# A change to a kernel

A Trainium2 kernel in raw Bass. Each change is traced through the code before it is run; then its result is given, and at the end why.

## The inputs

From the reference program:

~~~python
kernel_name = 'mk_gps_d1_gnn_r8_7035f7'
~~~

The reference program's inputs, by name, type and shape:

~~~text
x: float32 [6250, 256]
src: int32 [100000]
dst: int32 [100000]
edge_type_8: int32 [100000]
L0_gnn_bases: float32 [2, 30, 256, 256]
L0_gnn_coeffs: float32 [2, 8, 30]
L0_gnn_self_loops: float32 [2, 256, 256]
L0_mix_wq: float32 [256, 256]
L0_mix_bq: float32 [256]
L0_mix_wk: float32 [256, 256]
L0_mix_bk: float32 [256]
L0_mix_wv: float32 [256, 256]
L0_mix_bv: float32 [256]
L0_mix_wo: float32 [256, 256]
L0_mix_bo: float32 [256]
L0_ffn_router_w: float32 [32, 256]
L0_ffn_router_b: float32 [32]
L0_ffn_W1: float32 [32, 256, 64]
L0_ffn_b1: float32 [32, 64]
L0_ffn_W2: float32 [32, 64, 256]
L0_ffn_b2: float32 [32, 256]
~~~

## The kernel

This version passes the check below. Parts that the changes do not touch are left out, as marked.

~~~python
from contextlib import ExitStack
import numpy as np
import concourse.bass as bass
from concourse import mybir
F32 = mybir.dt.float32
F32R = mybir.dt.float32r
BF16 = mybir.dt.bfloat16
I32 = mybir.dt.int32
ALU = mybir.AluOpType
ACT = mybir.ActivationFunctionType
AX = mybir.AxisListType
ds = bass.ds
P = 128
N, D = 6250, 256
NB = -(-N // P)
NP = NB * P
LAST = N - (NB - 1) * P
# ... lines 18 to 20 left out
R = 8
NBASE = 30
TPG = 4
NG = -(-NT // TPG)
NTP = NG * TPG
RG = 16
FREE = 2
HALF = 2
# ... lines 29 to 41 stand in the diff
SEEN = {}
def reach(eng, sem, n=1):
    SEEN[sem.name] = SEEN.get(sem.name, 0) + n
    eng.wait_ge(sem, SEEN[sem.name])
class Scope:
    def __init__(self, nc, ctx, tag):
        self.nc, self.ctx, self.tag = nc, ctx, tag
    def sb(self, name, shape, dt=F32):
        return self.ctx.enter_context(self.nc.sbuf_tensor(f"{self.tag}_{name}", shape, dt))
    def ps(self, name, shape, dt=F32):
        return self.ctx.enter_context(self.nc.psum_tensor(f"{self.tag}_{name}", shape, dt))
    def sem(self, name):
        return self.nc.alloc_semaphore(f"{self.tag}_{name}")
class Shared:
    def __init__(self, nc, ctx):
        s = Scope(nc, ctx, "g")
        self.xT = s.sb("xT", [P, H2, NP])
        self.dst = s.sb("dst", [P, NTP])
        self.idx = s.sb("idx", [P, NTP], I32)
        self.bound = s.sb("bound", [1, P], I32)
        self.reuse = s.sb("reuse", [1, NG - RG], I32)
        self.iota = s.sb("iota", [P, P])
        self.ident = s.sb("ident", [P, P])
        self.zero = s.sb("zero", [P, P], BF16)
        self.blockno = s.sb("blockno", [P, NB + 1])
        self.dinv = s.sb("dinv", [P, NB])
        self.nodei = s.sb("nodei", [P, NB], I32)
        self.one = s.sb("one", [P, P], BF16)
# ... lines 70 to 75 stand in the diff
        self.table = [dram(f"table{l}", (NP * R, D), F32) for l in range(2)]
# ... lines 77 to 83 stand in the diff
    for q in range(4):
        at, p = (l * 4 + q) * R, q % 2 * (P // 2)
        eng.dma_start(wr[p + lo:p + hi, q // 2, :].rearrange("p (r o) -> p r o", r=R),
                      by_input(g.wrel[at:at + R, :])[lo:hi, :, :]).then_inc(sem, 16)
WEIGHTS_IN = 16 * 4
def table_rows(g, l, b):
    return g.table[l][ds(b * (P * R), P * R), :].rearrange("(p r) d -> p (r d)", r=R)
def startup(nc, g, a):
    G = 7
    NCH = NB // G
    PIECE = 2048
# ... lines 95 to 97 left out
    WB = 4
# ... lines 99 to 101 left out
    CH = [(lo, lo + 512) for lo in range(0, R * D, 512)]
    NC = len(CH)
    NPAIR = (NB + 1) // 2
    with ExitStack() as ctx:
        s = Scope(nc, ctx, "pre")
# ... lines 107 to 111 left out
        edge = xs[:, 0:2 * G, :].rearrange("p b d -> p (b d)").bitcast(I32)
        dsti, eti, srci, dl = (edge[:, k * NTP:(k + 1) * NTP] for k in range(4))
        before = s.sb("before", [P, NG - 1])
        b128i = s.sb("b128i", [P, 1], I32)
        b128 = s.sb("b128", [P, 1])
        bf = s.sb("bf", [P, 1])
        bi = s.sb("bi", [P, 1], I32)
        iti = s.sb("iti", [P, P], I32)
        bni = s.sb("bni", [P, NB + 1], I32)
        uio = s.sb("uio", [1, NG - RG], I32)
        ush = s.sb("ush", [1, NG - RG], I32)
        idi = s.sb("idi", [P, P], I32)
# ... lines 124 to 126 left out
        rows = s.sb("rows", [P, 2, R * D])
# ... lines 128 to 133 left out
        x_in = [s.sem(f"x_in{c}") for c in range(NCH)]
        x_pad, io, const_ok, e_in = (s.sem(n) for n in ("x_pad", "io", "const_ok", "e_in"))
        var_ok, std_ok, xn_ok, xT_ps, xT_ok = (s.sem(n) for n in ("var_ok", "std_ok", "xn_ok", "xT_ps", "xT_ok"))
        bi_ok, bi_out, bound_in = (s.sem(n) for n in ("bi_ok", "bi_out", "bound_in"))
        cf_in, w_ps, w_sb = (s.sem(n) for n in ("cf_in", "w_ps", "w_sb"))
        wr_in = [s.sem(f"wr_in{k}") for k in range(len(PARTS))]
        bs_in = [s.sem(f"bs_in{k}") for k in range(BUF)]
        w_out = [s.sem(f"w_out{k}") for k in range(WB)]
        whigh_ok, wlow_ok, high_ok, low_ok, chunk_ok, chunk_free = (s.sem(n) for n in (
            "whigh_ok", "wlow_ok", "high_ok", "low_ok", "chunk_ok", "chunk_free"))
        stored = [s.sem(f"stored{k}") for k in range(2)]
        dve_own = g.dve_own
        bases = [a["L0_gnn_bases"][l].rearrange("b (q i) o -> q b (i o)", q=4) for l in range(2)]
        block = ctx.enter_context(nc.Block())
        def chunk_at(b):
            return 1 if b == 1 else (b + 10) // G if b > 1 and (b + 10) % G == 0 and (b + 10) // G < NCH else 0
        def stage(n):
            if n % WB < 2 or n >= NPC:
                return wst[:, n % 2, :]
            at = 4 * G + (n % WB - 2) * (PIECE // D)
            return xs[0:4 * R, at:at + PIECE // D, :].rearrange("p b d -> p (b d)")
        def piece_after(b):
            c, late = divmod(b - EVERY - 1, EVERY)
            return NPC + c if late == 0 and 0 <= c < NPC else None
        @block.sync
        def _(eng):
            def rows_in(c):
                full = G if c < NCH - 1 else G - 1
                eng.dma_start(xs[:, c * G:c * G + full, :],
                              a["x"][c * G * P:(c * G + full) * P, :].rearrange("(b p) d -> p b d", p=P)).then_inc(x_in[c], 16)
                if full < G:
                    eng.dma_start(xs[0:LAST, NB - 1, :], a["x"][(NB - 1) * P:N, :]).then_inc(x_in[c], 16)
            def load(n):
                l, c = divmod(n, NPC)
# ... lines 168 to 176 left out
            for j, (lo, hi) in enumerate(PARTS):
                for k in range(WB):
                    eng.wait_ge(w_out[k], 16 * ((hi + WB - 1 - k) // WB))
                load_weights(eng, g, rows, 0, wr_in[j], lo * PIECE // D, hi * PIECE // D)
# ... lines 181 to 189 left out
        @block.gpsimd
        def _(eng):
            eng.memset(xs[:, NB - 1, :], 0.0).then_inc(x_pad, 1)
            eng.iota(idi[:, :], [[-1, P]], base=0, channel_multiplier=1).then_inc(io, 1)
            eng.iota(iti[:, :], [[1, P]], base=0, channel_multiplier=0).then_inc(io, 1)
            eng.iota(bni[:, :], [[P, NB + 1]], base=0, channel_multiplier=0).then_inc(io, 1)
            eng.iota(b128i[:, :], [[1, 1]], base=0, channel_multiplier=P).then_inc(io, 1)
            eng.iota(uio[:, :], [[1, NG - RG]], base=2, channel_multiplier=0).then_inc(io, 1)
            eng.iota(g.nodei[:, :], [[P, NB]], base=0, channel_multiplier=1).then_inc(io, 1)
            eng.memset(g.one[:, :], -1.0).then_inc(io, 1)
            eng.wait_ge(io, 7)
            nc.gpsimd.affine_select(out=g.notri[:, :], in_=g.one[:, :], compare_op=ALU.is_ge, fill=0.0, base=0,
# ... lines 202 to 206 left out
            eng.dma_start(dl[:, :], a["dst"][P - 1:P, :].to_broadcast([P, NTP])).then_inc(e_in, 16)
# ... lines 208 to 213 left out
        def _(eng):
            V = nc.vector
            def seq(ins):
                ins.then_inc(dve_own, 1)
                reach(eng, dve_own)
            def stats(c):
                eng.wait_ge(x_in[c], 16 if c < NCH - 1 else 32)
# ... lines 221 to 233 left out
            def low_part(b):
# ... lines 235 to 237 left out
                V.tensor_tensor(low[:, b % 2, :, :], g.xT[:, :, b * P:(b + 1) * P], high[:, b % 2, :, :],
                                ALU.subtract).then_inc(low_ok, 1)
            def edges():
# ... lines 241 to 244 left out
                last = dl[:, TPG - 1:(NG - 1) * TPG:TPG]
# ... lines 246 to 252 left out
            V.tensor_scalar(g.ident[:, :], idi[:, :], 0.0, None, ALU.is_equal).then_inc(const_ok, 1)
# ... lines 254 to 261 left out
            for n, (lo, hi) in enumerate(CH):
                eng.wait_ge(whigh_ok, n + 1)
                V.tensor_tensor(wlow[:, :, lo:hi], rows[:, :, lo:hi], whigh[:, :, lo:hi], ALU.subtract).then_inc(wlow_ok, 1)
# ... lines 265 to 320 left out
        def _(eng):
# ... lines 322 to 329 left out
            def weights(n):
                l, c = divmod(n, NPC)
# ... lines 332 to 334 left out
                for q in range(4):
                    i = 4 * n + q
                    eng.wait_ge(w_ps, i + 1)
                    nc.scalar.copy(stage(n)[:, q * 512:(q + 1) * 512], psum[0:4 * R, 6 + i % 2, :]).then_inc(w_sb, 1)
                eng.wait_ge(w_sb, 4 * n + 4)
                eng.dma_start(g.wrel[l * 4 * R:(l + 1) * 4 * R, c * PIECE:(c + 1) * PIECE], stage(n)).then_inc(w_out[k], 16)
            def high_part(b):
                eng.wait_ge(xT_ok, b // 2 + 1)
                nc.scalar.copy(high[:, b % 2, :, :], g.xT[:, :, b * P:(b + 1) * P]).then_inc(high_ok, 1)
            def store(b):
                if b >= 2:
                    eng.wait_ge(stored[b % 2], 16 * (b // 2))
                for n, (lo, hi) in enumerate(CH):
                    eng.wait_ge(chunk_ok, NC * b + n + 1)
                    nc.scalar.copy(rows[:, b % 2, lo:hi], psum[:, n, 0:hi - lo]).then_inc(chunk_free, 1)
                eng.wait_ge(chunk_free, NC * (b + 1))
                eng.dma_start(table_rows(g, 0, b), rows[:, b % 2, :]).then_inc(stored[b % 2], 16)
# ... lines 352 to 359 left out
            for lo, hi in CH:
                nc.scalar.copy(whigh[:, :, lo:hi], rows[:, :, lo:hi]).then_inc(whigh_ok, 1)
            eng.wait_ge(wlow_ok, NC)
            for b in range(NB):
# ... lines 364 to 366 left out
                if piece_after(b) is not None:
# ... lines 368 to 376 left out
class Aggregate:
    def __init__(self, nc, s, g, l):
        self.nc, self.g, self.l = nc, g, l
        self.width = D + 1 if l == 0 else D
        self.ring = s.sb("ring", [P, RG, TPG, ROW])
        self.col = s.sb("col", [P, P])
        self.oh = s.sb("oh", [P, HALF, TPG // HALF, P])
        self.pagg = s.ps("pagg", [P, 2, 512])
        sems = g.agg_sems
        self.pairs = s.sem("pairs")
        self.groups_in, self.gate, self.ring_ok = sems["groups_in"], sems["gate"], sems["ring_ok"]
        self.landed = [s.sem(f"landed{j}") for j in range(RG)]
# ... lines 389 to 391 left out
    def groups_of(self, eng, b):
        return (eng.value_load(self.g.bound[0:1, ds(b, 1)], min_val=0, max_val=NG - 1),
                eng.value_load(self.g.bound[0:1, ds(b + 1, 1)], min_val=0, max_val=NG - 1))
    def count(self, eng, between=None):
        for q in range(NG):
            eng.wait_ge(self.landed[q % RG], 16 * sum(min(TPG, NT - p * TPG) for p in range(q % RG, q + 1, RG)))
            eng.sem_inc(self.groups_in, 1)
            if between:
                between(q)
    def gather(self, eng):
        for q in range(NG):
            if q >= RG and q % FREE == 0:
                last = eng.value_load(self.g.reuse[0:1, q + FREE - 1 - RG:q + FREE - RG], min_val=2, max_val=NG + NB)
                eng.wait_ge(self.pairs, last)
                eng.sem_inc(self.gate, 1)
            for t in range(min(TPG, NT - q * TPG)):
                at = q * TPG + t
                eng.indirect_dma_start(self.ring[:, q % RG, t, 0:D], None, self.g.table[self.l][:, :],
                                       bass.IndirectOffsetOnAxis(ap=self.g.idx[:, at:at + 1], axis=0)
                                       ).then_inc(self.landed[q % RG], 16)
    def begin(self, eng):
        for h in range(HALF):
            eng.sem_inc(self.oh_free[h], 1)
        if self.l == 0:
            eng.sem_inc(self.agg_free, 2)
            for j in range(RG):
                ins = self.nc.vector.memset(self.ring[:, j, :, D:ROW], 1.0)
# ... lines 419 to 422 left out
    def onehots(self, eng, b, seq):
        n = TPG // HALF
        q0, q1 = self.groups_of(eng, b)
        seq(self.nc.vector.tensor_scalar(self.col[:, :], self.g.iota[:, :], self.g.blockno[:, ds(b, 1)], None, ALU.add))
        with eng.Fori(q0, q1 + 1) as q:
            for h in range(HALF):
                take(eng, self.oh_free[h])
                self.nc.vector.tensor_tensor(self.oh[:, h, :, :], self.col[:, :].unsqueeze(1).to_broadcast([P, n, P]),
                                             self.g.dst[:, ds(q * TPG + h * n, n)].unsqueeze(2).to_broadcast([P, n, P]),
                                             ALU.is_equal).then_inc(self.oh_ok[h], 1)
    def sum(self, eng, b, k):
# ... lines 434 to 437 left out
        with eng.Fori(q0, q1 + 1) as q:
            eng.wait_ge(self.groups_in, q + 1)
            for h in range(HALF):
                take(eng, self.oh_ok[h])
                for i in range(n):
                    t = h * n + i
                    mm = nc.tensor.matmul(pagg[:, k, 0:self.width], self.oh[:, h, i, :],
                                          self.ring[:, ds(q & (RG - 1), 1), t, 0:self.width].rearrange("p o n -> p (o n)"),
# ... lines 446 to 448 left out
                    elif i == n - 1:
                        mm.then_inc(self.oh_free[h], 1)
        nc.tensor.matmul(pagg[:, k, 0:2], g.zero[:, :], g.zero[:, 0:2], start=False, stop=True,
                         skip_group_check=True).then_inc(self.agg_ok, 1)
# ... lines 453 to 458 stand in the diff
        rows = s.sb("rows", [P, 2, R * D])
        whigh = s.sb("whigh", [P, H2, R * D], F32R)
        wlow = s.sb("wlow", [P, H2, R * D], F32R)
# ... lines 462 to 477 left out
        zrow = s.sb("zrow", [P, ROW])
        pm = s.ps("pm", [P, W, 512])
        po = s.ps("po", [P, 512])
# ... lines 481 to 483 left out
        wr_in, kv_in, zrow_ok, zeroed = (s.sem(n) for n in ("wr_in", "kv_in", "zrow_ok", "zeroed"))
        xn_ok, xT_ps, high_ok, low_ok, split_ok = (s.sem(n) for n in ("xn_ok", "xT_ps", "high_ok", "low_ok", "split_ok"))
        chunk_ok, chunk_free, half_ok, rows_ok = (s.sem(n) for n in ("chunk_ok", "chunk_free", "half_ok", "rows_ok"))
        p_ok, p_free, kt_ok, er_ok, kf_ok, kv_done = (s.sem(n) for n in (
            "p_ok", "p_free", "kt_ok", "er_ok", "kf_ok", "kv_done"))
        own_ps, own_ok, x1T_ok = (s.sem(n) for n in ("own_ps", "own_ok", "x1T_ok"))
        kept = [s.sem(f"kept{k}") for k in range(2)]
        stored = [s.sem(f"stored{k}") for k in range(2)]
        dve_own = g.dve_own
        row = lambda name: a[name].rearrange("(o d) -> o d", o=1).to_broadcast([P, D])
        mat = lambda name: a[name].rearrange("(h p) d -> p h d", p=P)
# ... lines 495 to 506 stand in the diff
            eng.dma_start(wkv[:, :, D:2 * D], mat("L0_mix_wv")).then_inc(kv_in, 16)
            eng.dma_start(bkv[:, 0:D], row("L0_mix_bk")).then_inc(kv_in, 16)
# ... lines 509 to 515 stand in the diff
        def _(eng):
            agg.gather(eng)
        @block.vector
        def _(eng):
            V = nc.vector
            def seq(ins):
                ins.then_inc(dve_own, 1)
                reach(eng, dve_own)
            def low_part(k):
                reach(eng, high_ok)
                V.tensor_tensor(low[:, k, :, :], x1T[:, k, :, :], high[:, k, :, :],
                                ALU.subtract).then_inc(low_ok, 1)
            def keys(k):
                reach(eng, er_ok)
                V.scalar_tensor_tensor(out=kf[:, k, :], in0=ke[:, k, :], scalar=1.0, in1=kr[:, k, :],
                                       op0=ALU.min, op1=ALU.add).then_inc(kf_ok, 1)
            def finish(b, k):
                reach(eng, agg.agg_ok)
                seq(V.tensor_scalar(dm[:, :], agg.pagg[:, k, D:D + 1], 1.0, None, ALU.max))
                seq(V.reciprocal(g.dinv[:, ds(b, 1)], dm[:, :]))
                reach(eng, own_ok)
                seq(V.scalar_tensor_tensor(out=xn[:, :], in0=agg.pagg[:, k, 0:D], scalar=g.dinv[:, ds(b, 1)],
                                           in1=own[:, :], op0=ALU.mult, op1=ALU.add))
                eng.sem_inc(agg.agg_free, 1)
                V.tensor_scalar(xn[:, :], xn[:, :], 0.0, None, ALU.max).then_inc(xn_ok, 1)
            def front(k):
                reach(eng, p_ok)
                V.tensor_tensor(kt[:, k, :], pk[:, 0:D], bkv[:, 0:D], ALU.add).then_inc(kt_ok, 1)
                V.tensor_tensor(vb[:, k, :, 0:P], pk[:, D:2 * D].rearrange("p (h n) -> p h n", h=H2),
                                bkv[:, D:2 * D].rearrange("p (h n) -> p h n", h=H2), ALU.add).then_inc(p_free, 1)
            def step(b, k, prev):
# ... lines 547 to 554 left out
            eng.sem_inc(p_free, 1)
            agg.begin(eng)
            V.memset(zrow[:, :], 0.0).then_inc(zrow_ok, 1)
            eng.wait_ge(zrow_ok, 1)
            V.memset(zrow[:, D:D + 1].bitcast(I32), SKIP).then_inc(zrow_ok, 1)
# ... lines 560 to 564 left out
            for h in range(H2):
                eng.wait_ge(split_ok, h + 1)
                ins = V.tensor_tensor(wlow[:, h, :], rows[:, h, :], whigh[:, h, :], ALU.subtract)
            ins.then_inc(split_ok, 1)
            eng.wait_ge(kv_in, 80)
            for b in range(NB):
                step(b, b % 2, b > 0)
# ... lines 572 to 574 left out
            for h in range(H2):
                V.tensor_tensor(g.kvn[:, h, 0:P], pkv[:, h * D:h * D + P], mask[:, :], ALU.mult)
                ins = V.tensor_copy(ksum[:, h:h + 1], pkv[:, h * D + P:h * D + P + 1])
            seq(ins)
            for h in range(H2):
                ins = V.tensor_scalar(g.kvn[:, h, P:], mask[:, 0:P:HD], ksum[:, h:h + 1], None, ALU.mult)
            seq(ins)
        @block.tensor
        def _(eng):
            def own(b):
                for h in range(H2):
                    mm = nc.tensor.matmul(po[:, 0:D], g.xT[:, h, b * P:(b + 1) * P], ws[:, h, :], start=(h == 0), stop=(h == H2 - 1))
# ... lines 587 to 592 left out
            def outer(k, last=False):
                reach(eng, kf_ok)
                n = LAST if last else P
                for h in range(H2):
                    mm = nc.tensor.matmul(pkv[:, h * D:h * D + P + 2], kf[0:n, k, h * P:(h + 1) * P], vb[0:n, k, h, :],
                                          start=False, stop=(last and h == H2 - 1), skip_group_check=True)
                if last:
# ... lines 600 to 610 left out
            def turn():
                reach(eng, xn_ok)
                for h in range(H2):
                    mm = nc.tensor.transpose(pT[:, h * P:(h + 1) * P], xn[:, h * P:(h + 1) * P], g.ident[:, :])
                mm.then_inc(xT_ps, 1)
            def step(b, k, prev):
# ... lines 617 to 632 left out
            for b in range(NB):
                step(b, b % 2, b > 0)
            multiply((NB - 1) % 2)
            outer((NB - 1) % 2, last=True)
            eng.sem_inc(agg.groups_in, -NG)
        @block.scalar
        def _(eng):
            def high_part(k):
                reach(eng, kept[k], 16)
                reach(eng, xT_ps)
                nc.scalar.copy(x1T[:, k, :, :], pT[:, 0:D].rearrange("p (h n) -> p h n", h=H2)).then_inc(x1T_ok, 1)
                reach(eng, x1T_ok)
                nc.scalar.copy(high[:, k, :, :], x1T[:, k, :, :]).then_inc(high_ok, 1)
            def keep(b, k):
                eng.dma_start(g.x1T[ds(b * P, P), :], x1T[:, k, :, :].rearrange("p h n -> p (h n)")).then_inc(kept[k], 16)
            def own_part():
                reach(eng, own_ps)
                nc.scalar.copy(own[:, :], po[:, 0:D]).then_inc(own_ok, 1)
            def store(b, k):
                reach(eng, stored[k], 16)
                for n in range(2 * W):
                    reach(eng, chunk_ok)
                    ins = nc.scalar.copy(rows[:, k, n * CW:(n + 1) * CW], pm[:, n % W, 0:CW])
                    if b == NB - 1 and n == W - 1:
                        ins.then_inc(half_ok, 1)
                        reach(eng, half_ok)
                        eng.sem_inc(chunk_free, 1)
                        eng.dma_start(table_rows(g, 1, b)[:, 0:W * CW], rows[:, k, 0:W * CW]).then_inc(stored[k], 16)
# ... lines 661 to 663 left out
                eng.sem_inc(chunk_free, 1)
                lo = W * CW if b == NB - 1 else 0
                eng.dma_start(table_rows(g, 1, b)[:, lo:], rows[:, k, lo:]).then_inc(stored[k], 16)
            def step(b, k, prev):
# ... lines 668 to 680 left out
            eng.sem_inc(chunk_free, W)
            for k in range(2):
                eng.sem_inc(stored[k], 16)
                eng.sem_inc(kept[k], 16)
            eng.wait_ge(wr_in, WEIGHTS_IN)
            for h in range(H2):
                nc.scalar.copy(whigh[:, h, :], rows[:, h, :]).then_inc(split_ok, 1)
            for b in range(NB):
                step(b, b % 2, b > 0)
            store(NB - 1, (NB - 1) % 2)
# ... lines 691 to 697 stand in the diff
        x1T = s.sb("x1T", [P, 2, H2, P])
        ws = s.sb("ws", [P, H2, D])
        xb = s.sb("xb", [P, 2, D])
        xf = s.sb("xf", [P, 2, D])
        on = s.sb("on", [P, 2, D])
        turned = s.sb("turned", [P, 2 * H2, P])
        rw = s.sb("rw", [P, H2, E])
        st = s.sb("st", [P, 8])
        rden = s.sb("rden", [P, 2, D // HD])
# ... lines 707 to 712 stand in the diff
        mx = s.sb("mx", [P, 2, 1])
        wq = s.sb("wq", [P, H2, D])
# ... lines 715 to 721 stand in the diff
        pT = s.ps("pT", [P, 2 * H2, P])
        pq = s.ps("pq", [P, 512])
        pnd = s.ps("pnd", [P, 2, 512])
        po = s.ps("po", [P, 2, 512])
        q_in, load, eps_ok = (s.sem(n) for n in ("q_in", "load", "eps_ok"))
        projected, queried, grown, copied, normed = (s.sem(n) for n in ("projected", "queried", "grown", "copied", "normed"))
        xb_in, x1T_in = ([s.sem(f"{n}{k}") for k in range(2)] for n in ("xb_in", "x1T_in"))
# ... lines 729 to 736 stand in the diff
        @block.sync
        def _(eng):
            eng.dma_start(wq[:, :, :], mat("L0_mix_wq")).then_inc(q_in, 16)
            eng.dma_start(bq[:, :], a["L0_mix_bq"]).then_inc(q_in, 16)
            eng.dma_start(wo[:, :, :], mat("L0_mix_wo")).then_inc(load, 16)
            eng.dma_start(ws[:, :, :], a["L0_gnn_self_loops"][1].rearrange("(h p) o -> p h o", p=P)).then_inc(load, 16)
            eng.dma_start(bo[:, :], a["L0_mix_bo"].rearrange("(o d) -> o d", o=1).to_broadcast([P, D])).then_inc(load, 16)
            eng.dma_start(rb[:, :], a["L0_ffn_router_b"].rearrange("(o d) -> o d", o=1).to_broadcast([P, E])).then_inc(load, 16)
            eng.dma_start(rw[:, :, :], a["L0_ffn_router_w"].rearrange("(h p) e -> p h e", p=P)).then_inc(load, 16)
            agg.count(eng)
# ... lines 747 to 752 stand in the diff
            def seq(ins):
                ins.then_inc(dve_own, 1)
                reach(eng, dve_own)
            def heads(ap):
                return ap.rearrange("p h (c e) -> p h c e", e=HD)
            def step(n, k, there):
                j, total, feature, attended, choice, ranked = 1 - k, there(-1), there(4), there(2), there(-4), there(-6)
                if there(0):
                    agg.onehots(eng, n, seq)
                if attended or total or ranked:
# ... lines 763 to 765 left out
                if choice:
                    mine = r.oh[:, ds((n - 4) * E, E)]
                    V.reciprocal(r.x2[:, ds(n - 4, 1), D + 2:D + 3], sd[:, j, :].unsqueeze(1))
                    ins = V.scalar_tensor_tensor(out=ch[:, 0, :], in0=rb[:, :], scalar=sd[:, j, :], in1=lg[:, j, :],
                                                 op0=ALU.mult, op1=ALU.add)
                if ranked:
                    ins = V.tensor_tensor(ch[:, 2, :], po[:, j, D:D + E], r.oh[:, ds((n - 6) * E, E)], ALU.mult)
                if feature:
                    ins = V.scalar_tensor_tensor(out=qf[:, k, :, :], in0=qe[:, j, :, :], scalar=1.0, in1=qr[:, j, :, :],
                                                 op0=ALU.min, op1=ALU.add)
                if attended:
                    both = pnd[:, j, 0:H2 * (P + C)].rearrange("p (h w) -> p h w", h=H2)
                    ins = V.tensor_scalar(rden[:, 0, :].rearrange("p (h c) -> p h c", h=H2), both[:, :, P:P + C], 1e-6, None, ALU.add)
                if total:
                    reach(eng, agg.agg_ok)
                    reach(eng, xb_in[j], 16)
                    ins = V.tensor_tensor(xb[:, j, :], xb[:, j, :], bo[:, :], ALU.add)
                if choice or ranked or attended or total:
                    seq(ins)
                if ranked:
                    ins = V.tensor_reduce(r.rank[:, ds(n - 6, 1)], ch[:, 2, :], AX.X, ALU.add)
                if choice:
                    ins = V.tensor_reduce(mx[:, 0, :], ch[:, 0, :], AX.X, ALU.max)
                if attended:
                    ins = V.reciprocal(rden[:, 1, :], rden[:, 0, :])
                if total:
                    ins = V.scalar_tensor_tensor(out=xb[:, j, :], in0=agg.pagg[:, j, 0:D], scalar=g.dinv[:, ds(n - 1, 1)],
# ... lines 793 to 798 stand in the diff
                if total:
                    eng.sem_inc(agg.agg_free, 1)
                    x2 = r.x2[:, ds(n - 1, 1), 0:D].rearrange("p o d -> p (o d)")
                    ins = V.tensor_tensor(x2, xb[:, j, :], po[:, j, 0:D], ALU.add)
                if attended:
                    ins = V.tensor_tensor(heads(on[:, k, :].rearrange("p (h w) -> p h w", h=H2)), heads(both[:, :, 0:P]),
                                          rden[:, 1, :].rearrange("p (h c) -> p h c", h=H2).unsqueeze(3)
                                          .to_broadcast([P, H2, C, HD]), ALU.mult)
                if choice or total:
                    seq(ins)
                if choice:
                    ins = V.tensor_reduce(mx[:, 1, :], ch[:, 1, :], AX.X, ALU.min)
                if total:
                    ins = V.bn_stats(st[:, 0:6], x2)
# ... lines 813 to 820 left out
                if choice:
                    ins = V.tensor_tensor(r.acc[:, k, :], r.acc[:, j, :], mine, ALU.add)
                if total:
                    V.tensor_copy(r.x2[:, ds(n - 1, 1), D + 1:D + 3], st[:, 6:8].unsqueeze(1))
                    ins = V.tensor_scalar(xf[:, k, :], x2, st[:, 6:7], None, ALU.subtract)
                if feature or attended or total or choice:
                    ins.then_inc(normed, 1)
            V.memset(r.x2[:, :, D + 3:ROW], 0.0)
            V.tensor_copy(r.x2[:, :, D:D + 1].bitcast(I32), g.nodei[:, :].unsqueeze(2))
# ... lines 830 to 839 stand in the diff
                j, more = 1 - k, there(3)
                if there(0):
                    agg.sum(eng, n, k)
                if there(3) or there(1) or there(-2) or there(-5):
# ... lines 844 to 846 left out
                if there(0):
                    reach(eng, x1T_in[k], 16)
                    for h in range(H2):
                        nc.tensor.matmul(po[:, k, 0:D], turned[:, h, :], wo[:, h, :], start=(h == 0), stop=False)
# ... lines 851 to 857 stand in the diff
                        for h in range(H2):
                            mm = nc.tensor.transpose(pT[:, at + h, :], src[:, j, h * P:(h + 1) * P], g.ident[:, :])
                if not more and (there(0) or there(-5)):
                    mm.then_inc(projected, 1)
                if there(-3):
                    for h in range(H2):
                        mm = nc.tensor.matmul(pq[:, D:D + E], turned[:, H2 + h, :], rw[:, h, :], start=(h == 0), stop=(h == H2 - 1))
# ... lines 865 to 878 left out
            steps(eng, step, RANKS)
            eng.sem_inc(agg.groups_in, -NG)
        @block.scalar
        def _(eng):
            def step(n, k, there):
                reach(eng, queried)
                if there(5):
                    for h in range(H2):
                        nc.scalar.activation(qe[:, k, h, :], pq[:, h * P:(h + 1) * P], ACT.Exp, bias=bq[:, h:h + 1])
                        ins = nc.scalar.activation(qr[:, k, h, :], pq[:, h * P:(h + 1) * P], ACT.Relu, bias=bq[:, h:h + 1])
                if there(-3):
                    nc.scalar.copy(lg[:, k, :], pq[:, D:D + E])
                    var = r.x2[:, ds(n - 3, 1), D + 2:D + 3].rearrange("p o d -> p (o d)")
                    ins = nc.scalar.activation(sd[:, k, :], var, ACT.Sqrt, bias=eps[:, :])
                if there(5) or there(-3):
                    ins.then_inc(grown, 1)
                lo, hi = (0 if there(1) else H2), (2 * H2 if there(-2) else H2)
# ... lines 896 to 902 stand in the diff
                    rows = LAST if n == NB - 1 else P
                    eng.dma_start(xb[0:rows, k, :], a["x"][ds(n * P, rows), :]).then_inc(xb_in[k], 16)
                if there(1):
                    eng.dma_start(x1T[:, 1 - k, :, :].rearrange("p h n -> p (h n)"), g.x1T[ds((n + 1) * P, P), :]).then_inc(x1T_in[1 - k], 16)
# ... lines 907 to 931 stand in the diff
        ws = s.sb("ws", [P, 4, H2 * HID + 1])
        xf = s.sb("xf", [P, 8, D])
        xT = flat[:, XS * ROW:XS * ROW + 2 * D].rearrange("p (k h n) -> p k h n", k=2, h=H2)
        hT = s.sb("hT", [HID + 1, 2, P])
# ... lines 936 to 977 stand in the diff
                                       xb[:, t % XS, 0:D], None, bounds_check=N - 1, oob_is_err=False
                                       ).then_inc(landed[t % XS], 16)
        @block.tensor
        def _(eng):
            def turn(t):
                for h in range(H2):
                    mm = nc.tensor.transpose(pT[:, t % 2, h * P:(h + 1) * P], xf[:, t % 8, h * P:(h + 1) * P], g.ident[:, :])
# ... lines 985 to 988 left out
                                          start=(h == 0), stop=(h == H2 - 1))
                mm.then_inc(h_ps, 1)
            def result(t):
# ... lines 992 to 1002 stand in the diff
                if t % XG == 0 and t < MAXT:
                    of.append(experts_of(eng, t))
                if t >= 6:
# ... lines 1006 to 1008 left out
                if 2 <= t < MAXT + 2:
                    eng.wait_ge(xT_ok, t - 1)
                if t < MAXT:
                    eng.wait_ge(xf_ok, t + 1)
                    turn(t)
                if 2 <= t < MAXT + 2:
# ... lines 1015 to 1017 left out
        @block.vector
        def _(eng):
            V = nc.vector
            def seq(ins):
# ... lines 1022 to 1029 stand in the diff
                V.tensor_scalar(xf[:, t % 8, :], x[:, 0:D], x[:, D + 1:D + 2], x[:, D + 2:D + 3],
                                ALU.subtract, ALU.mult).then_inc(xf_ok, 1)
            def result(t):
                eng.wait_ge(y_ps, t + 1)
# ... lines 1034 to 1062 stand in the diff
                if t + 6 < MAXT:
                    norm(t + 6)
                result(t)
        @block.scalar
        def _(eng):
            def turned(t):
                if t % XG == 0:
# ... lines 1070 to 1072 left out
                nc.scalar.copy(ws[:, t % 4, :].unsqueeze(1), w1[:, ds(of[-1][t % XG], 1), :])
                eng.wait_ge(xT_ps, t + 1)
                nc.scalar.copy(xT[:, t % 2, :, :], pT[:, t % 2, 0:D].rearrange("p (h n) -> p h n", h=H2)).then_inc(xT_ok, 1)
            def hidden(t):
                if t >= 2:
                    eng.wait_ge(y_ps, t - 1)
# ... lines 1079 to 1084 stand in the diff
            of = []
            for t in range(MAXT + 2):
                if t < MAXT:
                    turned(t)
                if t >= 2:
                    hidden(t - 2)
def program(nc, a, out):
    with ExitStack() as ctx:
        SEEN.clear()
        g = Shared(nc, ctx)
        had = nc.snapshot_sems()
        startup(nc, g, a)
        nc.clear_and_free_semaphores(nc.allocated_since(had))
# ... lines 1098 to 1107 stand in the diff
    return np.ascontiguousarray(padded.reshape(NTP, P).T)
def kernel(**inputs):
    import concourse.bacc as bacc
    from concourse.bass_utils import run_bass_kernel_spmd
# ... lines 1112 to 1122 left out
    first = np.zeros((P, E, H2 * HID + 1), np.float32)
    first[:, :, :H2 * HID] = np.asarray(layout.pop("L0_ffn_W1")).reshape(E, H2, P, HID).transpose(2, 0, 1, 3).reshape(P, E, H2 * HID)
    first[:HID, :, H2 * HID] = np.asarray(layout.pop("L0_ffn_b1")).T
    layout["ffn_first"] = first
# ... lines 1127 to 1134 left out
    out = nc.dram_tensor("out", (N, D), F32, kind="ExternalOutput").ap()
# ... lines 1136 to 1138 left out
~~~

## The check

Each version is built for the chip and then run in the instruction-level simulator with its race detector on. The run must end, and the outputs must be finite and agree with the reference within bounds. A version can fail by a data race, a semaphore race, a deadlock, NaN or inf, wrong values, a read of memory that it has not written, or a refusal by the build. The simulator fills memory that was never written with NaN and refuses most reads of bytes that still belong to an earlier tile.

## Change 1, to the kernel above

~~~diff
--- before.py
+++ after.py
@@ -29,13 +29,14 @@
 ROW = D + 4
 SKIP = 1 << 20
 XS, XG = 16, 4
+CAP = 6400
 WARM = 116
 HD = 32
 E, HID = 32, 64
 MAXT = (NP + E * (P - 1)) // P
 EPS = 1e-5
 PAD_DST = 8 * N
-assert MAXT % XS == 0
+assert MAXT % XS == 0 and CAP >= N + P and CAP % (2 * P) == 0
 def take(eng, sem, n=1):
     eng.wait_ge(sem, n)
     eng.sem_inc(sem, -n)
@@ -70,6 +71,7 @@
         self.notri = s.sb("notri", [P, P], BF16)
         self.kvn = s.sb("kvn", [P, H2, P + P // HD])
         self.dve_own, self.scattered = s.sem("dve_own"), s.sem("scattered")
+        self.placed, self.nearly, self.left = s.sem("placed"), s.sem("nearly"), s.sem("left")
         self.agg_sems = {n: s.sem(n) for n in ("groups_in", "gate", "ring_ok", "agg_ok", "agg_free",
                                                *(f"oh_ok{h}" for h in range(HALF)), *(f"oh_free{h}" for h in range(HALF)))}
         dram = lambda name, shape, dt: nc.dram_tensor(name, shape, dt).ap()
@@ -77,7 +79,7 @@
         self.x1T = dram("x1T", (NP, D), F32)
         self.wrel = dram("wrel", (2 * 4 * R, D * D // 4), F32)
         self.bounds = dram("bounds", (P,), I32)
-        self.bucket = dram("bucket", (MAXT * P, ROW), F32)
+        self.bucket = dram("bucket", (E * CAP + P, ROW), F32)
 def by_input(ap):
     return ap.rearrange("r (p o) -> p r o", p=D // 4)
 def load_weights(eng, g, wr, l, sem, lo=0, hi=D // 4):
@@ -453,6 +455,8 @@
 def gnn_first(nc, g, a):
     W = 2
     CW = R * D // (2 * W)
+    FILLS = 8
+    EF = E // FILLS
     with ExitStack() as ctx:
         s = Scope(nc, ctx, "gnn0")
         agg = Aggregate(nc, s, g, 0)
@@ -495,12 +499,13 @@
         block = ctx.enter_context(nc.Block())
         @block.sync
         def _(eng):
-            ZT = MAXT // XS
             def zeros(q):
-                if q % 12 == 6 and q // 12 < XS:
-                    c = q // 12
-                    eng.dma_start(g.bucket[c * ZT * P:(c + 1) * ZT * P, :].rearrange("(t p) d -> p t d", p=P),
-                                  zrow[:, :].unsqueeze(1).to_broadcast([P, ZT, ROW])).then_inc(zeroed, 16)
+                c, at = divmod(q, 20)
+                if at == 6 and c < FILLS:
+                    first = g.bucket[0:E * CAP, :].rearrange("(e c) d -> c e d", c=CAP)[0:P, c * EF:(c + 1) * EF, :]
+                    eng.dma_start(first, zrow[:, :].unsqueeze(1).to_broadcast([P, EF, ROW])).then_inc(zeroed, 16)
+                elif at == 6 and c == FILLS:
+                    eng.dma_start(g.bucket[E * CAP:, :], zrow[:, :]).then_inc(zeroed, 16)
             load_weights(eng, g, rows, 1, wr_in)
             eng.dma_start(ws[:, :, :], a["L0_gnn_self_loops"][0].rearrange("(h p) o -> p h o", p=P)).then_inc(kv_in, 16)
             eng.dma_start(wkv[:, :, 0:D], mat("L0_mix_wk")).then_inc(kv_in, 16)
@@ -509,7 +514,7 @@
             eng.dma_start(bkv[:, D:2 * D], row("L0_mix_bv")).then_inc(kv_in, 16)
             eng.wait_ge(zrow_ok, 2)
             agg.count(eng, zeros)
-            eng.wait_ge(zeroed, 16 * XS)
+            eng.wait_ge(zeroed, 16 * (FILLS + 1))
             eng.wait_ge(kv_in, 80)
             eng.wait_ge(wr_in, WEIGHTS_IN)
         @block.gpsimd
@@ -691,7 +696,7 @@
             for k in range(2):
                 reach(eng, stored[k], 32 if k == (NB - 1) % 2 else 16)
                 reach(eng, kept[k], 16)
-def gnn_second(nc, g, a, r):
+def gnn_second(nc, g, a, r, block):
     with ExitStack() as ctx:
         s = Scope(nc, ctx, "gnn1")
         agg = Aggregate(nc, s, g, 1)
@@ -707,6 +712,8 @@
         eps = s.sb("eps", [P, 1])
         rb = s.sb("rb", [P, E])
         below = s.sb("below", [P, E])
+        two = s.sb("two", [2, 1])
+        ecap = s.sb("ecap", [2, E], BF16)
         lg = s.sb("lg", [P, 2, E])
         sd = s.sb("sd", [P, 2, 1])
         ch = s.sb("ch", [P, 3, E])
@@ -715,7 +722,7 @@
         wo = s.sb("wo", [P, H2, D])
         bo = s.sb("bo", [P, D])
         bq = s.sb("bq", [P, H2])
-        idle = s.sb("idle", [P, 1])
+        idle = s.sb("idle", [P, 2])
         qe = s.sb("qe", [P, 2, H2, P])
         qr = s.sb("qr", [P, 2, H2, P])
         qf = s.sb("qf", [P, 2, H2, P])
@@ -729,8 +736,8 @@
         dve_own = g.dve_own
         FIRST, TURNS, RANKS, END = -5, NB + 2, NB + 4, NB + 5
         C = P // HD
+        SURE = NB - 12
         mat = lambda name: a[name].rearrange("(h p) d -> p h d", p=P)
-        block = ctx.enter_context(nc.Block())
         def steps(eng, step, end):
             for n in range(FIRST, end + 1):
                 step(n, n % 2, lambda lag: 0 <= n + lag < NB)
@@ -747,6 +754,13 @@
         @block.gpsimd
         def _(eng):
             agg.gather(eng)
+            for b in range(NB):
+                if b == 0 or b > SURE:
+                    eng.wait_ge(g.placed, max(b, SURE) + 1)
+                eng.indirect_dma_start(g.bucket[:, :], bass.IndirectOffsetOnAxis(ap=r.posi[:, b:b + 1], axis=0),
+                                       r.x2[:, b, :], None).then_inc(g.scattered, 16)
+                if b == NB - 5:
+                    eng.sem_inc(g.nearly, 1)
         @block.vector
         def _(eng):
             V = nc.vector
@@ -793,6 +807,8 @@
                                                  in1=xb[:, j, :], op0=ALU.mult, op1=ALU.add)
                 if choice or ranked or attended or total:
                     seq(ins)
+                if ranked:
+                    V.tensor_copy(r.posi[:, ds(n - 6, 1)], r.rank[:, ds(n - 6, 1)]).then_inc(g.placed, 1)
                 if choice:
                     ins = V.scalar_tensor_tensor(out=ch[:, 1, :], in0=ch[:, 0, :], scalar=mx[:, 0, :], in1=below[:, :],
                                                  op0=ALU.is_equal, op1=ALU.mult)
@@ -830,10 +846,14 @@
             agg.begin(eng)
             V.memset(eps[:, :], EPS).then_inc(eps_ok, 1)
             V.memset(r.acc[:, :, :], 0.0)
+            seq(V.tensor_scalar(two[:, :], g.ident[0:2, 0:1], float(CAP - 4 * P), float(2 * P), ALU.mult, ALU.add))
+            V.tensor_scalar(ecap[:, :], g.iota[0:2, 0:E], two[:, 0:1], None, ALU.mult)
             seq(V.tensor_scalar(below[:, :], g.iota[:, 0:E], -float(E), None, ALU.add))
             eng.wait_ge(load, 80)
             steps(eng, step, END)
             agg.end(eng)
+            eng.wait_ge(g.placed, NB)
+            eng.sem_inc(g.left, 1)
         @block.tensor
         def _(eng):
             def step(n, k, there):
@@ -851,7 +871,8 @@
                     for h in range(H2):
                         mm = nc.tensor.matmul(po[:, k, 0:D], x1T[:, k, h, :], ws[:, h, :], start=False, stop=(h == H2 - 1))
                 if there(-5):
-                    nc.tensor.matmul(po[:, k, D:D + E], g.one[:, :], r.acc[:, j, :], start=True, stop=False)
+                    nc.tensor.matmul(po[:, k, D:D + E], g.one[0:2, :], ecap[:, :], start=True, stop=False)
+                    nc.tensor.matmul(po[:, k, D:D + E], g.one[:, :], r.acc[:, j, :], start=False, stop=False)
                     mm = nc.tensor.matmul(po[:, k, D:D + E], g.notri[:, :], r.oh[:, ds((n - 5) * E, E)], start=False, stop=True)
                 for lag, src, at in ((1, on, 0), (-2, xf, H2)):
                     if there(lag):
@@ -896,7 +917,7 @@
                 if lo < hi:
                     ins = nc.scalar.copy(turned[:, lo:hi, :], pT[:, lo:hi, :])
                 else:
-                    ins = nc.scalar.copy(idle[:, :], bq[:, 0:1])
+                    ins = nc.scalar.copy(idle[:, 0:1], bq[:, 0:1])
                 if n < TURNS:
                     ins.then_inc(copied, 1)
                 if there(0):
@@ -907,25 +928,28 @@
             eng.wait_ge(q_in, 32)
             eng.wait_ge(eps_ok, 1)
             steps(eng, step, TURNS)
+            nc.scalar.copy(idle[:, 1:2], bq[:, 0:1]).then_inc(g.left, 1)
 class Routed:
     def __init__(self, s):
         self.x2 = s.sb("x2", [P, NB, ROW])
         self.oh = s.sb("oh", [P, NB * E], BF16)
         self.rank = s.sb("rank", [P, NB])
+        self.posi = s.sb("posi", [P, NB], I32)
         self.acc = s.sb("acc", [P, 2, E], BF16)
-def experts(nc, g, a, r, out):
+def experts(nc, g, a, r, out, block):
     with ExitStack() as ctx:
         s = Scope(nc, ctx, "exp")
         less = s.sb("less", [P, E, E])
-        part = s.sb("part", [P, NB * E])
-        tl = s.sb("tl", [1, MAXT, E])
         cnt = s.sb("cnt", [P, 4, E])
         cnti = s.sb("cnti", [P, 2, E], I32)
-        pos = s.sb("pos", [P, 2, NB])
-        posi = s.sb("posi", [P, NB], I32)
-        te = s.sb("te", [1, MAXT])
+        te = s.sb("te", [1, 4, MAXT])
         tei = s.sb("tei", [1, MAXT], I32)
+        rowi = s.sb("rowi", [1, MAXT], I32)
+        step = s.sb("step", [1, 2, E])
+        over = s.sb("over", [1, E])
+        last = s.sb("last", [1, E + 1])
         flat = g.xT[:, :, :].rearrange("p h n -> p (h n)")
+        tl = flat[0:1, 0:3 * MAXT * E].rearrange("p (k t e) -> p k t e", k=3, t=MAXT)
         xb = flat[:, 0:XS * ROW].rearrange("p (t d) -> p t d", d=ROW)
         w1 = s.sb("w1", [P, E, H2 * HID + 1])
         w2 = s.sb("w2", [HID + 1, E, D])
@@ -936,42 +960,35 @@
         psum = s.ps("psum", [P, 8, 512])
         pc = psum
         pT, ph, py = psum[:, 0:2, :], psum[0:HID, 2:4, :], psum[:, 4:6, :]
-        cnt_ps, pos_ok, tiles_ok, ones_ok, nearly = (s.sem(n) for n in ("cnt_ps", "pos_ok", "tiles_ok", "ones_ok", "nearly"))
+        cnt_ps, tiles_ok, ones_ok = (s.sem(n) for n in ("cnt_ps", "tiles_ok", "ones_ok"))
         dve_own, scattered = g.dve_own, g.scattered
         xf_ok, xT_ps, xT_ok, h_ps, h_ok, y_ps, y_ok = (s.sem(n) for n in (
             "xf_ok", "xT_ps", "xT_ok", "h_ps", "h_ok", "y_ps", "y_ok"))
-        x_in = [s.sem(f"x_in{k}") for k in range(XS // XG)]
+        x_in = [s.sem(f"x_in{k}") for k in range(XS)]
         w_in = s.sem("w_in")
         landed = [s.sem(f"landed{k}") for k in range(XS)]
-        block = ctx.enter_context(nc.Block())
-        EARLY = 8
+        values = nc.values_load_multi_w_load_instructions
         def experts_of(eng, t):
-            return nc.values_load_multi_w_load_instructions(
-                tei[0:1, t:t + XG], engines=[eng.engine], min_val=0, max_val=E - 1,
-                skip_runtime_bounds_check_because="a tile's expert is limited to E - 1 when it is made")[1]
+            return values(tei[0:1, t:t + XG], engines=[eng.engine], min_val=0, max_val=E - 1,
+                          skip_runtime_bounds_check_because="a tile's expert is limited to E - 1 when it is made")[1]
         @block.sync
         def _(eng):
+            eng.wait_ge(g.left, 2)
             eng.dma_start(w1[:, :, :], a["ffn_first"]).then_inc(w_in, 16)
             eng.dma_start(w2[:, :, :], a["ffn_second"]).then_inc(w_in, 16)
+            eng.wait_ge(tiles_ok, 1)
             eng.wait_ge(scattered, 16 * NB)
-            for c in range(MAXT // XG):
-                lo = c * XG % XS
-                for u in range(lo, lo + XG):
-                    if c * XG >= XS:
-                        eng.wait_ge(landed[u], 16 * (c * XG // XS))
-                eng.dma_start(xb[:, lo:lo + XG, :], g.bucket[c * XG * P:(c + 1) * XG * P, :].rearrange("(t p) d -> p t d", p=P)
-                              ).then_inc(x_in[c % (XS // XG)], 16)
+            for t in range(MAXT):
+                if t % XG == 0:
+                    at = values(rowi[0:1, t:t + XG], engines=[eng.engine], min_val=0, max_val=E * CAP,
+                                skip_runtime_bounds_check_because="a tile lies in its expert's rows or the spare ones")[1]
+                if t >= XS:
+                    eng.wait_ge(landed[t % XS], 16 * (t // XS))
+                eng.dma_start(xb[:, t % XS, :], g.bucket[ds(at[t % XG], P), :]).then_inc(x_in[t % XS], 16)
             for k in range(XS):
                 eng.wait_ge(landed[k], 16 * (MAXT // XS))
         @block.gpsimd
         def _(eng):
-            for b in range(NB):
-                if b == 0 or b == EARLY:
-                    eng.wait_ge(pos_ok, 1 if b == 0 else 2)
-                eng.indirect_dma_start(g.bucket[:, :], bass.IndirectOffsetOnAxis(ap=posi[:, b:b + 1], axis=0),
-                                       r.x2[:, b, :], None).then_inc(scattered, 16)
-                if b == NB - 5:
-                    eng.sem_inc(nearly, 1)
             for t in range(MAXT):
                 eng.wait_ge(y_ok, t + 1)
                 eng.indirect_dma_start(out[:, :], bass.IndirectOffsetOnAxis(ap=xb[:, t % XS, D:D + 1].bitcast(I32), axis=0),
@@ -992,11 +1009,12 @@
                 nc.tensor.matmul(py[:, t % 2, 0:D], hT[:, t % 2, :],
                                  w2[:, ds(of[t // XG][t % XG], 1), :].rearrange("p o d -> p (o d)"),
                                  start=True, stop=True).then_inc(y_ps, 1)
+            eng.wait_ge(g.left, 2)
             nc.tensor.matmul(pc[:, 4, 0:E], g.one[:, :], r.acc[:, (NB + 3) % 2, :], start=True, stop=True).then_inc(cnt_ps, 1)
             eng.wait_ge(tiles_ok, 1)
             eng.wait_ge(w_in, 32)
             of = []
-            eng.wait_ge(nearly, 1)
+            eng.wait_ge(g.nearly, 1)
             for n in range(WARM):
                 nc.tensor.matmul(psum[:, 6 + n % 2, :], g.one[:, :], r.oh[:, 0:512], start=True, stop=True)
             for t in range(MAXT + 4):
@@ -1022,8 +1040,7 @@
                 ins.then_inc(dve_own, 1)
                 reach(eng, dve_own)
             def norm(t):
-                if t % XG == 0:
-                    eng.wait_ge(x_in[t % XS // XG], 16 * (t // XS + 1))
+                eng.wait_ge(x_in[t % XS], 16 * (t // XS + 1))
                 if t >= 8:
                     eng.wait_ge(xT_ps, t - 7)
                 x = xb[:, t % XS, :]
@@ -1034,29 +1051,39 @@
                 x = xb[:, t % XS, 0:D]
                 V.scalar_tensor_tensor(out=x, in0=py[:, t % 2, 0:D], scalar=0.0, in1=x, op0=ALU.max, op1=ALU.add).then_inc(y_ok, 1)
             row = g.iota[:, 0:E]
+            eng.wait_ge(g.left, 2)
             V.memset(hT[HID:HID + 1, :, :], 1.0).then_inc(ones_ok, 1)
             seq(V.tensor_tensor(less[:, :, :], row.unsqueeze(1).to_broadcast([P, E, E]),
                                 row.unsqueeze(2).to_broadcast([P, E, E]), ALU.is_lt))
             eng.wait_ge(cnt_ps, 1)
             seq(V.tensor_scalar(cnt[:, 0, :], pc[:, 4, 0:E], float(P - 1), None, ALU.add))
             seq(V.tensor_copy(cnti[:, 0, :], cnt[:, 0, :]))
+            V.memset(last[:, E:], float(E * CAP))
+            seq(V.tensor_scalar(over[:, :], cnt[0:1, 0, :], -float(2 * P - 1), 0.0, ALU.add, ALU.max))
+            seq(V.scalar_tensor_tensor(out=last[:, 0:E], in0=g.iota[0:1, 0:E], scalar=float(CAP), in1=over[:, :],
+                                       op0=ALU.mult, op1=ALU.add))
+            V.tensor_tensor(step[:, 1, :], last[:, 1:], last[:, 0:E], ALU.subtract)
             seq(V.tensor_scalar(cnti[:, 1, :], cnti[:, 0, :], 7, None, ALU.logical_shift_right))
             seq(V.tensor_copy(cnt[:, 1, :], cnti[:, 1, :]))
             seq(V.tensor_tensor(less[:, :, :], less[:, :, :], cnt[:, 1, :].unsqueeze(1).to_broadcast([P, E, E]), ALU.mult))
             seq(V.tensor_reduce(cnt[:, 2, :], less[:, :, :], AX.X, ALU.add))
-            seq(V.tensor_scalar(cnt[:, 3, :], cnt[:, 2, :], float(P), None, ALU.mult))
-            by_block = lambda ap, lo, hi: ap[:, lo * E:hi * E].rearrange("p (b e) -> p b e", e=E)
-            for lo, hi in ((0, EARLY), (EARLY, NB)):
-                seq(V.tensor_tensor(by_block(part, lo, hi), by_block(r.oh, lo, hi),
-                                    cnt[:, 3, :].unsqueeze(1).to_broadcast([P, hi - lo, E]), ALU.mult))
-                seq(V.tensor_reduce(pos[:, 0, lo:hi], by_block(part, lo, hi), AX.X, ALU.add))
-                seq(V.tensor_tensor(pos[:, 1, lo:hi], pos[:, 0, lo:hi], r.rank[:, lo:hi], ALU.add))
-                V.tensor_copy(posi[:, lo:hi], pos[:, 1, lo:hi]).then_inc(pos_ok, 1)
             seq(V.tensor_tensor(cnt[:, 0, :], cnt[:, 1, :], cnt[:, 2, :], ALU.add))
-            seq(V.tensor_tensor(tl[:, :, :], cnt[0:1, 0, :].unsqueeze(1).to_broadcast([1, MAXT, E]),
+            V.tensor_scalar(step[:, 0, :], cnt[0:1, 1, :], -float(P), float(CAP), ALU.mult, ALU.add)
+            seq(V.tensor_tensor(tl[:, 0, :, :], cnt[0:1, 0, :].unsqueeze(1).to_broadcast([1, MAXT, E]),
                                 g.iota[0:1, 0:MAXT].unsqueeze(2).to_broadcast([1, MAXT, E]), ALU.is_le))
-            seq(V.tensor_reduce(te[:, :], tl[:, :, :], AX.X, ALU.add))
-            V.tensor_scalar(tei[:, :], te[:, :], float(E - 1), None, ALU.min).then_inc(tiles_ok, 1)
+            for k in range(2):
+                ins = V.tensor_tensor(tl[:, 1 + k, :, :], tl[:, 0, :, :], step[:, k, :].unsqueeze(1).to_broadcast([1, MAXT, E]),
+                                      ALU.mult)
+            seq(ins)
+            for k in range(3):
+                ins = V.tensor_reduce(te[:, k, :], tl[:, k, :, :], AX.X, ALU.add)
+            seq(ins)
+            V.tensor_scalar(tei[:, :], te[:, 0, :], float(E - 1), None, ALU.min)
+            seq(V.scalar_tensor_tensor(out=te[:, 3, :], in0=g.iota[0:1, 0:MAXT], scalar=float(P), in1=te[:, 1, :],
+                                       op0=ALU.mult, op1=ALU.add))
+            seq(V.scalar_tensor_tensor(out=te[:, 1, :], in0=te[:, 2, :], scalar=last[:, 0:1], in1=te[:, 3, :],
+                                       op0=ALU.add, op1=ALU.min))
+            V.tensor_copy(rowi[:, :], te[:, 1, :]).then_inc(tiles_ok, 1)
             for t in range(6):
                 norm(t)
             for t in range(MAXT):
@@ -1079,6 +1106,7 @@
                 eng.wait_ge(h_ps, t + 1)
                 nc.scalar.activation(hT[0:HID, t % 2, :], ph[:, t % 2, 0:P], ACT.Relu,
                                      bias=ws[0:HID, t % 4, H2 * HID:]).then_inc(h_ok, 1)
+            eng.wait_ge(g.left, 2)
             eng.wait_ge(ones_ok, 1)
             eng.wait_ge(tiles_ok, 1)
             eng.wait_ge(w_in, 32)
@@ -1098,10 +1126,9 @@
         nc.all_engine_barrier()
         gnn_first(nc, g, a)
         r = Routed(Scope(nc, ctx, "rt"))
-        gnn_second(nc, g, a, r)
-        nc.clear_and_free_semaphores(nc.allocated_since(had))
-        nc.all_engine_barrier()
-        experts(nc, g, a, r, out)
+        with nc.Block() as block:
+            gnn_second(nc, g, a, r, block)
+            experts(nc, g, a, r, out, block)
 def by_partition(edges, fill):
     padded = np.full((NTP * P,), fill, edges.dtype)
     padded[:NE] = edges
~~~

### Trace

1. Hunks in order.
- Constants: `CAP = 6400`, with an assert.
- `Shared`: semaphores `placed`, `nearly`, `left`; `bucket` becomes `E * CAP + P` rows.
- `gnn_first`: zero fills become 8 strided DMAs plus one for the spare rows; the wait becomes `16 * (FILLS + 1)`.
- `gnn_second`: takes `block`; adds `two`, `ecap`, a wider `idle`, scatters on gpsimd, `posi` written by vector, an `ecap` matmul, and two increments of `left`.
- `experts`: shares the block; `tl` moves into `flat` (`g.xT`); new row arithmetic; one load per tile with a register address; waits on `left`.
- `program`: one Block; the semaphore clear and the barrier between the phases go.

2. Sizes. N = 6250, NB = 49, NP = 6272. MAXT = (6272 + 32·127)//128 = 10336//128 = 80; 80 % 16 = 0. CAP 6400 ≥ 6378 and 6400 % 256 = 0, so the assert holds. Spare rows start at 204800; the bucket has 204928 rows.

3. Zero fills. EF = 4; `first` is rows 0..127 of four experts, shape [128, 4, ROW], matching the broadcast of `zrow`. q = 6, 26, ..., 146 give c = 0..7 and q = 166 gives c = 8. Are there at least 167 groups? The old code needed q = 6 + 12·15 = 186 to issue all 16 fills for its wait of 16·XS, and it passed, so NG > 186. Nine fills meet 144.

4. Which rows are zeroed, and which read? Expert e's rows start at e·CAP, and only its first 128 are zeroed. `ecap` makes the base: `two` on partitions 0 and 1 is ident[0:2, 0] = (1, 0) times (6400−512) plus 256, giving (6144, 256). `ecap` = iota·two, if iota[p, j] = j: 6144·e and 256·e. In BF16, 6144·e = 2048·3e with 3e ≤ 93, exact; 256·e is exact. Their sum is 6400·e.

5. `g.one` is memset to −1.0 in startup. The matmul of `g.one[0:2, :]` with `ecap` then gives −6400·e unless `one` is later changed. The existing count matmul uses `g.one` with `r.acc`, and `cnt = pc + (P−1)` must be a positive count, so either `one` is made positive in left-out lines or `acc` holds negative counts. `notri` is `affine_select` of `one`, whose values are −1 as well. The one-hot `mine` comes from `ch[:, 1]` (is_equal times `below`, where below = iota − 32, negative) reduced by min; the line forming `mine` is left out. Is the sign of `iota` the clue? `col = iota + blockno` compared to `dst` with PAD_DST positive does not settle it. `blockno` comes from b·128.

6. Test the sign further. `rank` = sum of po·oh. Old position = sum(oh·cnt3) + rank, with cnt3 ≥ 0 and po = one·acc + notri·oh. For old rank ≥ 0, with `oh` = +1, po must be ≥ 0, so `one` would be positive. With one = −1 and oh = +1, cnt would be −count+127, which is wrong. With oh = −1, po is positive but rank is negative. So for the passing version `one` must be +1 by then, with oh = +1; the name `notri` and the left-out lines 254 to 261 leave room for rewriting. Another reading: `notri` is made while `one` is −1, as strictly lower minus full, and one·acc includes the current block: acc for b+1 adds `mine` at step b+4, and the matmul at n = b+5 reads acc[:, j], the value written at n−1 with k = j. That is acc including block b. So po = all ones·(acc through b) − notri part, giving count of earlier rows exactly if one = +1 and notri = −1 on its triangle. This explains both the −1 fill and the name, and needs `one` = +1 later. The count read `acc[:, (NB+3) % 2]` agrees with this. So `one` is +1 at use, and the new product is +6400·e.7. `posi`. After `seq` covers the rank reduction (one in-order Vector queue, waited on `dve_own`), the copy increments `placed`. First use n = 6, last n = 54 = END, so `placed` reaches 49. On gpsimd, b = 0 waits for 38 (SURE = 37), which covers b = 0..37; b = 38 waits for 39, and b = 48 for 49. `r.x2` columns for block b are written at n = b+1 and n = b+4, before n = b+6. That closes with the `placed` waits.

8. `po` flags. The new first matmul has `start=True` on columns D..D+E and the `acc` one becomes `start=False`, so one group stays. The 0:D group of that bank was ended by the `stop` line earlier. A K = 2 operand at partition 0, BF16 with BF16, is legal. `ecap` is written before `seq(below)`, and tensor reads it only for n ≥ 5, behind vector's `normed` increments; the exact wait is in left-out lines.

9. Removed barrier: does anything of the second phase still touch freed SBUF or PSUM when the experts start? Sync, tensor, vector and scalar all wait `g.left` ≥ 2. Scalar's increment sits on its last copy. Vector's follows `wait_ge(g.placed, NB)`, and its n = 54 step consumed tensor's last matmul (n = 53). Sync's `agg.count` waited every gather, and gpsimd's remaining scatters use `r.x2` and `r.posi`, which live in the outer scope. No wait on `left` depends on a scatter, so no cycle forms.

10. `tl` takes 7680 floats of `flat` (12544) on partition 0, over `xb` (0..4159) and `xT` (4160..4671). Sync loads `xb` after `tiles_ok`, and scalar writes `xT` after `tiles_ok`; the increment is on the last copy, behind all `tl` reads. The printed second phase has no read of `g.xT`.

11. Row arithmetic. cnt0 = count + 127, over = max(count − 128, 0), last[e] = 6400e + over, last[32] = 204800. te[1] + 128t = 6400e + 128·(tile within e); te[2] + last[0] = last[e]; the minimum is taken. Count 300: starts 0, 128, 172. Count 50: start 0, zeros in rows 50..127 with SKIP. Spare tile: 204800. No read reaches unwritten rows. Each dependent step has a `seq` between, and `step[:, 1]` is followed by several.

12. Loads: t = 0..15 have no slot wait; t = 16 waits landed[0] ≥ 16, t = 79 waits landed[15] ≥ 64. `norm` waits `x_in[t % 16]` ≥ 16(t//16+1). The counts agree. `rowi` is read after `tiles_ok`, and bucket after all 49 scatters.

13. Overlap at the tail: for count 300, rows 172..255 appear in tiles 1 and 2, so `out` receives those nodes twice from two indirect DMAs, with nothing ordering them. Values: both tiles load the untouched bucket, use the same expert and compute the same row, so either order stores equal numbers. Is it a race? Consecutive scatters name `out[:, :]` whole and were already unordered, so a check by access pattern would have refused them before; one that resolves runtime rows could newly object. The printed lines do not decide this.

14. Fills and semaphores. Roughly 130 semaphores are live without the clear, under the 256 on the core, of which some are reserved. `dve_own` lies in `g` and its `SEEN` count continues. Added SBUF is a few hundred bytes, while `part` and `tl` leave the experts. The second set of engine functions in one Block is for the builder; the Trainium skill does not say.

15. Weighing. Addresses, waits and aliases close. The riskiest new access is the doubled write to `out`, harmless in value because the reload from `g.bucket[ds(at[t % XG], P), :]` reads rows nobody changes; SBUF reuse is closed by `eng.wait_ge(g.left, 2)`. The forecast is a pass, with a data race on `out` as the main alternative.

Verdict before the run: it passes the check (chance of passing: 70 in 100).

### Result

The version failed with a data race.

~~~text
RaceCondition: Single-core race (core 0)
WRITE(out) without proper synchronization with prior op WRITE(out) that updates exp_landed0 to 16, but this WRITE only waited on exp_landed0 >= 0. Both are SDMA packets (numbered per (queue, engine) ring, over the whole run, in the order their producers registered them): prior is packet #1619 on SWDGE queue 0 (qPoolDynamic) engine 0; current is packet #1620 on SWDGE queue 0 (qPoolDynamic) engine 0: same ring (engine 0), but no packet from #1619 up to (not including) #1620 carries DMB or WB, and a bit on the later packet itself orders nothing before it. Remedy: DMB or WB on the earlier packet ( [cut]
Prior Instruction I-29866 :  PL DMACopy out=[dt.float32@out_set:[[256, 6250], [1, 256]]] in=[dt.float32@g_xT_set:[[12544, 128], [1, 256]], dt.int32@g_xT_set+256:[[12544, 128], [1, 1]], R[Pool_val_6249_29864]] queue=qPoolDynamic mode=Copy oob_is_err=False cce_op=AluOpType.bypass single_packet=False ant_dge_precooked=False  update:S[exp_landed0]+=16
Current Instruction I-29870 :  PL DMACopy out=[dt.float32@out_set:[[256, 6250], [1, 256]]] in=[dt.float32@g_xT_set+260:[[12544, 128], [1, 256]], dt.int32@g_xT_set+516:[[12544, 128], [1, 1]], R[Pool_val_6249_29868]] queue=qPoolDynamic mode=Copy oob_is_err=False cce_op=AluOpType.bypass single_packet=False ant_dge_precooked=False  update:S[exp_landed1]+=16
~~~

## Trying a fix

Step 13 found it: packets #1619 and #1620 are the scatters of tiles 0 and 1, sharing rows of `out`, and `exp_landed0` was waited only to 0. Overlap never passes the preceding tile, so each scatter must wait for that tile's `landed`; same-ring order does not supply this.

~~~diff
--- before.py
+++ after.py
@@ -992,4 +992,6 @@
             for t in range(MAXT):
                 eng.wait_ge(y_ok, t + 1)
+                if t:
+                    eng.wait_ge(landed[(t - 1) % XS], 16 * ((t - 1) // XS + 1))
                 eng.indirect_dma_start(out[:, :], bass.IndirectOffsetOnAxis(ap=xb[:, t % XS, D:D + 1].bitcast(I32), axis=0),
                                        xb[:, t % XS, 0:D], None, bounds_check=N - 1, oob_is_err=False
~~~

Tile 1 waits `landed[0]` to 16, tile 16 waits `landed[15]` to 16, tile 17 `landed[0]` to 32, and tile 79 `landed[14]` to 80. Each count is complete after the preceding scatter alone, and the next increment of that semaphore is issued later on gpsimd, so neither a deadlock nor a semaphore race is added. The chain also orders non-neighbours. The remaining risk is a fault in later tiles that the first stop hid, which the row arithmetic makes unlikely. Chance of passing: 88 in 100.

The patched version passed the check.

The pass confirms that ordering the scatters clears the race. The patched version was not run on a chip. The wait cures the fault but adds more order than needed: at most an expert's last tile overlaps the one before it, yet every scatter from tile 1 on waits. That gives up the overlap of scatters over the 16 slots. Repeated nodes are still written twice, now in order.

## Why change 1 failed

Two writes to one row of `out` need a completed wait between them. The Trainium skill's DMA page likewise says that two DMAs through one engine are not ordered. Before the change, packed positions put each node in one tile only, so the scatters needed none. Both writes should carry equal bytes, so by the code only the checker objects (not run on a chip).

The trace in hindsight. Step 13 reached the place, found the double write and left it: "The printed lines do not decide this." They did. It said itself that a check by access pattern would have refused the old scatters, and did not draw the conclusion. The passing kernel issued the same consecutive scatters with no wait between them on `landed`, and passed a check with its race detector on. A detector that took the whole of `out` would have refused that kernel, so it must resolve the rows. The step's own 300-node example, with rows 172..255 in tiles 1 and 2, then gives the race. Equal values answer the comparison with the reference, not the race detector.

Step 15 then ranked the race below a pass, calling it "harmless in value". Step 14's "a few hundred bytes" holds for the second phase's new tiles; in the experts `te` alone grows from 320 to 1280 bytes, more than paid for by the removed `tl` and `part`.

To carry over. When a change lets two tiles cover the same rows, check whether their scatters to DRAM are ordered; equal values do not satisfy a race check. If the earlier version passed with unordered scatters into one tensor, its rows must have been disjoint, so test whether they still are.
